# A change to a kernel

A Trainium2 kernel in raw Bass. Each change is traced through the code before it is run; then its result is given, and at the end why.

## The kernel

This version passes the check below. Parts that the changes do not touch are left out, as marked.

~~~python
from contextlib import ExitStack
import concourse.bass as bass
import numpy as np
from concourse import mybir
ALU = mybir.AluOpType
ACT = mybir.ActivationFunctionType
AX = mybir.AxisListType
F32 = mybir.dt.float32
F32R = mybir.dt.float32r
I32 = mybir.dt.int32
U32 = mybir.dt.uint32
P = 128
D = 512
KC = D // P
B, S = 2, 2048
T = B * S
TILES = T // P
# ... lines 18 to 27 left out
E, TOPK, NG, TOPG, EPG = 32, 6, 4, 2, 8
# ... lines 29 to 34 left out
MINT = 4
MAXT = T * TOPK // P + E * MINT
NIDS = 4
IDROW = MAXT // NIDS
# ... lines 39 to 46 left out
def mask_table():
# ... lines 48 to 54 left out
    rows = [row(0, True), row(1, False), row(2, False), row(4, True)]
    return np.where(np.stack(rows), 0.0, NEG).astype(np.float32)
# ... lines 57 to 63 left out
    def sem(name):
        sems.append(nc.alloc_semaphore(name))
        return sems[-1]
    sb = lambda name, shape, dt=F32: ctx.enter_context(nc.sbuf_tensor(name, shape, dt))
# ... lines 68 to 71 left out
def mm3(pe, out, lhs, rhs, first, last, **kw):
    pe.matmul(out, lhs[0], rhs[1], start=first, stop=False, **kw)
# ... lines 74 to 76 left out
    def __init__(self, eng, sem, base=0):
        self.eng, self.sem, self.base, self.n = eng, sem, base, 0
# ... lines 79 to 83 left out
def at(ap, i):
    rest = " ".join("bcdefg"[:len(ap.shape) - 1])
    first = rest.split()[0]
    return ap[bass.ds(i, 1)].rearrange(f"a {rest} -> (a {first}) {' '.join(rest.split()[1:])}")
def rstd_chain(dve, c, mv, r, tmp):
# ... lines 89 to 94 left out
    c(dve.tensor_scalar(tmp[:, :], tmp[:, :], -0.5, 1.5, ALU.mult, ALU.add))
# ... lines 96 to 98 left out
def phase_front(nc, env):
    ctx, sb, ps, sem = scope(nc)
# ... lines 101 to 105 left out
    xn_v = env.xn_d[0:T, :].rearrange("(g j p) d -> g p j d", p=P, j=GT)
    v_v = env.v_d.rearrange("(g j p) d -> g p j d", p=P, j=GT)
    with ctx:
# ... lines 109 to 119 left out
        wg = [sb(f"f_wg{h}", [P, KC, E], F32R) for h in range(2)]
# ... lines 121 to 128 left out
        x_in = [sem(f"f_x_in{i}") for i in range(2)]
# ... lines 130 to 140 left out
        weights = [
# ... lines 142 to 145 left out
            (env.gate_w.rearrange("(c p) n -> p c n", p=P), wg, KC, E),
# ... lines 147 to 161 left out
        def _(sp):
# ... lines 163 to 166 left out
            for b in range(2):
                sp.dma_start(x_sb[b][:, :, :], x_v[b]).then_inc(x_in[b], 16)
            def group(g, b, tok, more):
                pick = (lambda d: d[g]) if isinstance(g, int) else (lambda d: at(d, g))
                sp.wait_ge(normed, g + 3)
                sp.dma_start(pick(xn_v), xn[b][:, :, :]).then_inc(xn_out[b], 16)
                if more:
                    sp.dma_start(x_sb[b][:, :, :], at(x_v, g + 2)).then_inc(x_in[b], 16)
# ... lines 175 to 185 left out
            with sp.Fori(0, GROUPS // 2 - 1) as gp:
                for b in range(2):
                    group(2 * gp + b, b, bass.ds((2 * gp + b) * G, G), True)
# ... lines 189 to 191 left out
        def _(pool):
# ... lines 193 to 196 left out
            with pool.Fori(0, GROUPS // 2) as gp:
                for b in range(2):
                    pool.wait_ge(xn_out[b], 16 * gp + 16)
                    pool.sem_inc(xn_free, 1)
                    pool.wait_ge(st_out[b], 112 * gp + 112)
                    pool.sem_inc(st_free, 1)
        @block.scalar
        def _(act):
# ... lines 205 to 220 left out
            with act.Fori(0, GROUPS // 2 - 1) as gp:
# ... lines 222 to 226 left out
        def _(dve):
            dve.sem_inc(normed, 2)
            dve.sem_inc(xn_free, 2)
            dve.sem_inc(st_free, 2)
            dve.sem_inc(lo_done, RING)
# ... lines 232 to 235 left out
            class Norm:
# ... lines 237 to 239 left out
                def stats(self, j):
                    if j == 0:
                        dve.wait_ge(x_in[self.b], 16 * self.gp + 16)
                    self.c(dve.bn_stats(st[:, j, :], x_sb[self.b][:, j, :]))
                def variance(self):
# ... lines 245 to 249 left out
                    dve.tensor_scalar(var[:, :], mv[:, :, 1], EPS, None, ALU.add).then_inc(var_ready, 1)
# ... lines 251 to 268 left out
            def lo(g, b, n=None):
                for j in range(ITEMS):
                    if j == 4:
                        dve.wait_ge(full, g * ITEMS + j + 1)
                        dve.tensor_copy(env.logits[:, bass.ds(g * GT, GT), :],
                                        psum(b, j)[:, 0:GT * E].rearrange("p (j e) -> p j e", e=E))\
# ... lines 275 to 294 left out
            with dve.Fori(0, GROUPS // 2 - 1) as gp:
# ... lines 296 to 300 left out
        def _(pe):
            pe.wait_ge(id_step, 2)
            pe.wait_ge(w_used, len(weights))
            with pe.Fori(0, GROUPS // 2) as gp:
                for b in range(2):
# ... lines 306 to 319 left out
                    for j in range(GT):
                        for c in range(KC):
                            ins = mm3(pe, o[:, j * E:(j + 1) * E], x2(c, slice(j * P, j * P + P)),
# ... lines 323 to 335 left out
                    pe.wait_ge(lo_done, g * ITEMS + 6 + RING)
                    for m in range(4):
                        o = out(10 + m)
                        ins = mm3(pe, o[:, :], [wk[h][:, 0, m * P:(m + 1) * P] for h in range(2)],
                                  [lat[h][:, :] for h in range(2)], True, True)
                        ins.then_inc(full, 1)
                    for j in range(GT):
                        o = out(14 + j)
                        ins = mm3(pe, o[:, :], [lat[h][:, j * P:(j + 1) * P] for h in range(2)],
                                  [wv[h][:, 0, :] for h in range(2)], True, True)
                        ins.then_inc(full, 1)
def phase_route(nc, env, first_loads, first_built, first_split):
    ctx, sb, ps, sem = scope(nc)
    TE = TILES * E
    with ctx:
        lc = sb("r_lc", [P, TILES, NG, EPG])
        gmax = sb("r_gmax", [P, TILES, NG])
        cmp = sb("r_cmp", [P, TILES, NG])
        rank = sb("r_rank", [P, TILES, NG])
        v8 = sb("r_v8", [P, TILES, 8])
        i8 = sb("r_i8", [P, TILES, 8], U32)
        i8f = sb("r_i8f", [P, TILES, 8])
        ex = sb("r_ex", [P, TILES, TOPK])
        wsum = sb("r_wsum", [P, TILES])
        eid = sb("r_eid", [P, E])
        hot = [sb(f"r_hot{k}", [P, TILES, E]) for k in range(TOPK)]
        hit = sb("r_hit", [P, TILES, E])
        before = sb("r_before", [P, P])
        ones = sb("r_ones", [P, P])
        one_row = sb("r_one_row", [P, TE])
        cnt = sb("r_cnt", [P, E, TILES])
        run = sb("r_run", [P, E, TILES])
        start = sb("r_start", [P, E])
        tot = sb("r_tot", [P, E])
        nt_i = sb("r_nt_i", [P, E], I32)
        nt_s = sb("r_nt_s", [P, E], I32)
        nt = sb("r_nt", [P, E])
        last = sb("r_last", [P, E])
        base = sb("r_base", [P, E])
        pos = sb("r_pos", [P, TILES, E])
# ... lines 376 to 381 stand in the diff
        pc = ps("r_pc", [P, 2, 512])
        dve_step, c_ready, e_in, e_out = sem("r_dve"), sem("r_c"), sem("r_e_in"), sem("r_e_out")
        hits, counted, zeroed = sem("r_hits"), sem("r_counted"), sem("r_zeroed")
        block = ctx.enter_context(nc.Block())
        te = lambda t: t.rearrange("p t e -> p (t e)")
        @block.gpsimd
        def _(pool):
            c = Chain(pool, c_ready)
            c(pool.iota(eid[:, :], [[1, E]], base=0, channel_multiplier=0,
                        allow_small_or_imprecise_dtypes=True))
            c(pool.iota(env.tokid[:, :], [[P, TILES]], base=0, channel_multiplier=1,
                        allow_small_or_imprecise_dtypes=True))
            c(pool.memset(ones[:, :], 1.0))
            c(pool.memset(one_row[:, :], 1.0))
            c(pool.memset(spare[:, :, 1], 0.0))
            c(pool.iota(spare[:, :, 0], [[1, P]], base=T, channel_multiplier=0,
                        allow_small_or_imprecise_dtypes=True))
            c(pool.memset(before[:, :], 1.0))
            c(pool.memset(zrow[:, :], 0.0))
            c.wait()
            c(pool.affine_select(out=before[:, :], in_=before[:, :], compare_op=ALU.is_gt, fill=0.0,
                                 base=0, pattern=[[1, P]], channel_multiplier=-1))
            first_built(pool)
        @block.sync
        def _(sp):
            first_loads(sp)
            sp.wait_ge(c_ready, 9)
            rows = env.ids_d.rearrange("(h r n) a -> h r (n a)", n=P, h=NIDS)
            for h in range(NIDS):
                sp.dma_start(rows[h], spare[:, :, :].rearrange("r n a -> r (n a)")).then_inc(zeroed, 16)
            sums = env.acc_d.rearrange("(i p) d -> p i d", p=P)
            for i in range(0, TILES + 1, 11):
                sp.dma_start(sums[:, i:i + 11, :], zrow[:, :].unsqueeze(1).to_broadcast([P, 11, D])).then_inc(zeroed, 16)
            sp.dma_start(env.xn_d[T:T + P, :], zrow[:, :]).then_inc(zeroed, 16)
            sp.wait_ge(zeroed, 16 * (NIDS + 4))
        @block.scalar
        def _(act):
            first_split(act)
            act.wait_ge(e_in, 1)
# ... lines 421 to 431 left out
        def _(dve):
            c = Chain(dve, dve_step)
            def do(ins):
                c(ins)
                c.wait()
# ... lines 437 to 440 left out
            for h in range(NG):
                for lo, hi, op in ((0, h, ALU.is_gt), (h + 1, NG, ALU.is_ge)):
# ... lines 443 to 447 left out
                    do(dve.tensor_tensor(rank[:, :, lo:hi], rank[:, :, lo:hi], cmp[:, :, lo:hi], ALU.add))
            do(dve.tensor_scalar(rank[:, :, :], rank[:, :, :], TOPG - 0.5, NEG, ALU.is_gt, ALU.mult))
            do(dve.tensor_tensor(lc[:, :, :, :], lc[:, :, :, :],
                                 rank[:, :, :].unsqueeze(3).to_broadcast([P, TILES, NG, EPG]), ALU.add))
            flat = lc[:, :, :, :].rearrange("p t g e -> p t (g e)")
            for t in range(TILES):
                c(dve.max(v8[:, t, :], flat[:, t, :]))
            c.wait()
            for t in range(TILES):
                ins = dve.max_index(i8[:, t, :], v8[:, t, :], flat[:, t, :])
                c(ins)
            c.wait()
            dve.sem_inc(e_in, 1)
            do(dve.tensor_copy(i8f[:, :, :], i8[:, :, :]))
            dve.wait_ge(c_ready, 9)
            for k in range(TOPK):
                c(dve.tensor_tensor(hot[k][:, :, :], i8f[:, :, k:k + 1].to_broadcast([P, TILES, E]),
                                    eid[:, :].unsqueeze(1).to_broadcast([P, TILES, E]), ALU.is_equal))
            c.wait()
            do(dve.tensor_tensor(hit[:, :, :], hot[0][:, :, :], hot[1][:, :, :], ALU.add))
            for k in range(2, TOPK):
                do(dve.tensor_tensor(hit[:, :, :], hit[:, :, :], hot[k][:, :, :], ALU.add))
            dve.sem_inc(hits, 1)
            dve.wait_ge(e_out, 1)
            do(dve.tensor_scalar(ex[:, :, :], ex[:, :, :], 1.0, None, ALU.add))
            do(dve.reciprocal(ex[:, :, :], ex[:, :, :]))
            do(dve.tensor_reduce(wsum[:, :], ex[:, :, :], AX.X, ALU.add))
            do(dve.reciprocal(wsum[:, :], wsum[:, :]))
            do(dve.tensor_tensor(env.wexp[:, :, :], ex[:, :, :],
                                 wsum[:, :].unsqueeze(2).to_broadcast([P, TILES, TOPK]), ALU.mult))
            dve.wait_ge(counted, 1)
            do(dve.tensor_copy(cnt[:, :, :].rearrange("p e t -> p t e"),
                               pc[:, :, :].rearrange("p h (t e) -> p (h t) e", e=E)))
            do(dve.tensor_tensor_scan(run[:, :, :].rearrange("p e t -> p (e t)"), one_row[:, :],
                                      cnt[:, :, :].rearrange("p e t -> p (e t)"), 0.0, ALU.mult, ALU.add))
            c(dve.memset(start[:, 0:1], 0.0))
            do(dve.tensor_copy(start[:, 1:E], run[:, 0:E - 1, TILES - 1]))
            do(dve.tensor_tensor(tot[:, :], run[:, :, TILES - 1], start[:, :], ALU.subtract))
            do(dve.tensor_scalar(nt_i[:, :], tot[:, :], float(P - 1), None, ALU.add))
            do(dve.tensor_scalar(nt_s[:, :], nt_i[:, :], 7, None, ALU.logical_shift_right))
            do(dve.tensor_scalar(nt[:, :], nt_s[:, :], float(MINT), None, ALU.max))
            do(dve.tensor_tensor_scan(last[:, :], one_row[:, 0:E], nt[:, :], 0.0, ALU.mult, ALU.add))
# ... lines 490 to 496 stand in the diff
            do(dve.tensor_tensor(pos[:, :, :].rearrange("p t e -> p e t"), run[:, :, :],
                                 base[:, :].unsqueeze(2).to_broadcast([P, E, TILES]), ALU.add))
            do(dve.tensor_tensor(te(pos[:, :, :]), te(pos[:, :, :]),
                                 pr[:, :, :].rearrange("p h n -> p (h n)"), ALU.add))
# ... lines 501 to 507 stand in the diff
    QR = 3
    N = TILES * NH
    HH = NH // 2
    GH = 4
    NGR = NH // GH
    KW = PERSIST + P
    W = 2 * P + PERSIST
    ST = 3 * HD
    LAG = 5
    SR = 3
    PR = 3
    TR = 8
    CH = (0, P + PERSIST)
    ON_ACT = (1, 3, 5)
    ON_DVE = tuple(p for p in range(HH) if p not in ON_ACT)
    with ctx:
        qs = [sb(f"a_q{i}", [ST, NH, P], F32R) for i in range(QR)]
        ks = sb("a_k", [ST, R, NH, KW], F32R)
        vb = [sb(f"a_v{i}", [P, NH, HD]) for i in range(R)]
        kp = sb("a_kp", [ST, B, NH, PERSIST], F32R)
        vd = sb("a_vd", [P, B, 2, HD])
        vp = [sb(f"a_vp{i}", [P, 2, HH, HD]) for i in range(B)]
        sel = sb("a_sel", [NH, NGR, GH, HD])
        mask = [sb(f"a_mask{i}", [P, W]) for i in range(4)]
        rl = [sb(f"a_rl{i}", [P, P]) for i in range(2)]
        wo = [sb(f"a_wo{h}", [P, KC, D], F32R) for h in range(2)]
        wraw = env.raw_gu0[:, :, :, :].rearrange("p c a m -> p (c a m)")[:, 0:KC * D].rearrange("p (c n) -> p c n", c=KC)
        k_once, v_once, mask_in, wo_in = sem("a_k_once"), sem("a_v_once"), sem("a_mask_in"), sem("a_wo_in")
        cleared, vp_low, pers_ready = sem("a_cleared"), sem("a_vp_low"), sem("a_pers_ready")
        raw_cleared = sem("a_raw_cleared")
        wo_hi, wo_split = sem("a_wo_hi"), sem("a_wo_split")
        q_in = [sem(f"a_q_in{i}") for i in range(QR)]
        kv_in = [sem(f"a_kv_in{i}") for i in range(R)]
        s_full, s_used, p_ready, pp_ready = sem("a_s_full"), sem("a_s_used"), sem("a_p_ready"), sem("a_pp_ready")
        pT_full, pT_act, pT_dve, pv_done = sem("a_pT_full"), sem("a_pT_act"), sem("a_pT_dve"), sem("a_pv_done")
        rl_ready, x_full, x_out, pers_done = sem("a_rl_ready"), sem("a_x_full"), sem("a_x_out"), sem("a_pers_done")
        spread_full, r_ready, o_ready = sem("a_spread_full"), sem("a_r_ready"), sem("a_o_ready")
        o_hi, o_split, y_full, y_ready = sem("a_o_hi"), sem("a_o_split"), sem("a_y_full"), sem("a_y_ready")
        y_out = [sem(f"a_y_out{i}") for i in range(2)]
# ... lines 547 to 634 left out
        slot6 = [sb(f"a_slot6{i}", [P, TOPK], I32) for i in range(2)]
# ... lines 636 to 664 left out
        def _(pool):
            def gather(u, half):
                pool.wait_ge(p_ready, u * NH + (half + 1) * HH)
                if u:
                    pool.wait_ge(x_full, u)
                pool.tensor_copy(pp[half][:, :].rearrange("p (h k) -> p h k", h=HH), pr[half][:, :, P:P + PERSIST])\
                    .then_inc(pp_ready, 1)
            def scatter(u, ks_):
                for k in ks_:
                    pool.indirect_dma_start(
                        env.ids_d, bass.IndirectOffsetOnAxis(ap=slot6[u % 2][:, k:k + 1].bitcast(U32), axis=0),
                        pair[u % 2][:, k, :], None).then_inc(scat[u % 2], 16)
            for u in range(TILES):
                gather(u, 0)
                if u >= 2:
                    pool.wait_ge(scat[u % 2], 16 * TOPK * (u // 2))
                pool.tensor_copy(slot6[u % 2][:, :], env.slot_i[:, u, :]).then_inc(copied, 1)
# ... lines 682 to 685 left out
                gather(u, 1)
# ... lines 687 to 861 left out
        def _(dve):
            dve.wait_ge(mask_in, 64)
            def top(s):
# ... lines 865 to 870 left out
                dve.tensor_tensor_reduce(out=sm[s % SR][:, :], in0=psS[s % SR][:, PERSIST:2 * KW], in1=m[:, :],
                                         scale=-SCALE, scalar=3.0e38, op0=ALU.add, op1=ALU.min,
# ... lines 873 to 884 left out
                    dve.wait_ge(x_full, u - 1)
                dve.reciprocal(rl[u % 2][:, 0:NH], rs[u % 2][:, :]).then_inc(rl_ready, 1)
            def divide(u):
                dve.wait_ge(pers_done, u + 1)
                dve.wait_ge(r_ready, u + 1)
                if u:
                    dve.wait_ge(o_split, u)
                dve.tensor_tensor(o[:, :, :], psO[:, :, :], rb[:, :, :], ALU.mult).then_inc(o_ready, 1)
            def out_lo(u):
                dve.wait_ge(o_hi, u + 1)
                dve.tensor_tensor(oT[1][:, :, :], o[:, :, :], f(oT[0][:, :, :]), ALU.subtract)\
                   .then_inc(o_split, 1)
            def finish(u):
                if u >= 2:
                    dve.wait_ge(y_out[u % 2], 16 * (u // 2))
                dve.wait_ge(y_full, u + 1)
                dve.tensor_copy(y[u % 2][:, :], psXY[:, :]).then_inc(y_ready, 1)
            dve.wait_ge(wo_hi, 1)
            dve.tensor_tensor(wo[1][:, :, :], wraw[:, :, :], f(wo[0][:, :, :]), ALU.subtract).then_inc(wo_split, 1)
            for s in range(SR):
                top(s)
            for s in STEPS:
                if s + SR < N:
                    top(s + SR)
                if (u := tile_of(s, X_AT - 3)) is not None:
                    invert(u)
                if s < N:
                    copy_out(s)
                if (u := tile_of(s, X_AT + 4)) is not None:
                    divide(u)
                if (u := tile_of(s, X_AT + 5)) is not None:
                    out_lo(u)
                if (u := tile_of(s, X_AT + 12)) is not None:
                    finish(u)
def phase_experts(nc, env):
    ctx, sb, ps, sem = scope(nc, (env.w0_in,))
    with ctx:
        raw_gu = [env.raw_gu0, sb("e_rawgu1", [P, KC, 2, M])]
        raw_d = [env.raw_d0, sb("e_rawd1", [P, MC, D])]
# ... lines 924 to 932 stand in the diff
        hv = sb("e_h", [P, M])
        hT = [sb(f"e_hT{h}", [P, MC, P], F32R) for h in range(2)]
        y = sb("e_y", [P, D])
        yw = sb("e_yw", [P, D])
        psX = ps("e_psX", [P, KC, P])
        psH = ps("e_psH", [P, MC, P])
        psG = ps("e_psG", [P, D])
        psU = ps("e_psU", [P, D])
        psY = ps("e_psY", [P, D])
        pt = ps("t_pt", [P, NIDS, 2, P])
        CR = 3
        done = lambda i: i + 1 + CR
        cleared, passed, begun = sem("e_cleared"), sem("e_passed"), sem("e_begun")
# ... lines 946 to 952 stand in the diff
        y_full, y_ready, y_free, y_out = sem("e_y_full"), sem("e_y_ready"), sem("e_y_free"), sem("e_y_out")
        ws_ready, to_ready, yw_ready = sem("e_ws_ready"), sem("e_to_ready"), sem("e_yw_ready")
        block = ctx.enter_context(nc.Block())
        def first_of(eng, e, most=MAXT, least=0):
            e = slice(e, e + 1) if isinstance(e, int) else bass.ds(e, 1)
            return eng.value_load(env.first[0:1, e], min_val=least, max_val=most)
        def experts(eng, begin, tile, split, load, finish):
            def one(e, half, b, start=None):
                first = isinstance(start, int)
                if start is None:
                    start = first_of(eng, e, MAXT - MINT)
                end = []
                begin(e)
                for j in range(3):
                    def part():
                        if j == 1:
                            end.append(first_of(eng, e + 1))
                        if not (isinstance(e, int) and e == E - 1):
                            split(e + 1, half + b, 1 - b, start, j)
                    tile(start + j, b, b if j == 2 else None if first else 1 - b, j, part)
                with eng.Fori(start + 3, end[0]) as i:
                    tile(i, b, b, 2, lambda: None)
                if not (isinstance(e, int) and e + 3 >= E):
                    load(e + 3, 1 - b)
                return end[0]
            load(0, 0)
            load(1, 1)
            for j in range(3):
                split(0, 0, 0, None, j)
            load(2, 0)
            one(0, 0, 0, 0)
            with eng.Fori(0, E // 2 - 2) as ep:
                end = one(2 * ep + 1, ep, 1)
                one(2 * ep + 2, ep + 1, 0, end)
            end = None
            for e in range(E - 3, E):
                end = one(e, e // 2, e % 2, end)
            finish(end, 1)
        nothing = lambda *_: None
        @block.gpsimd
        def _(pool):
# ... lines 994 to 1008 stand in the diff
                pool.tensor_copy(ws[:, :], env.wslot[:, one(i)]).then_inc(ws_ready, 1)
            def add(i):
                if not isinstance(i, int) or i:
                    pool.wait_ge(y_out, 16 * i)
                    pool.sem_inc(y_free, 1)
                pool.tensor_copy(to[:, :], env.ids[:, one(i)]).then_inc(to_ready, 1)
                pool.wait_ge(yw_ready, done(i))
                pool.wait_ge(to_ready, i + 1)
                pool.sem_inc(passed, 1)
                pool.indirect_dma_start(env.acc_d, bass.IndirectOffsetOnAxis(ap=to[:, :].bitcast(U32), axis=0),
# ... lines 1019 to 1030 stand in the diff
                add(end + k)
# ... lines 1032 to 1037 stand in the diff
            for h in range(NIDS):
                sp.dma_start(pairs[h][:, :, :].rearrange("r n a -> r (n a)"), rows[h]).then_inc(ids_in, 16)
            sp.wait_ge(cleared, 1)
            def part_of(e, b, part):
                wgt = lambda w: w[e] if isinstance(e, int) else at(w, e)
                if part < 2:
                    w = (env.w_gate, env.w_up)[part]
                    sp.dma_start(raw_gu[b][:, :, part, :], wgt(w).rearrange("(c p) m -> p c m", p=P)).then_inc(w_in[b], 16)
                else:
                    sp.dma_start(raw_d[b][:, 0:MC - 1, :],
                                 wgt(env.w_down)[0:2 * P, :].rearrange("(c p) n -> p c n", p=P)).then_inc(w_in[b], 16)
                    sp.dma_start(raw_d[b][0:MR, MC - 1, :], wgt(env.w_down)[2 * P:M, :]).then_inc(w_in[b], 16)
            def load(e, b):
                if isinstance(e, int) and e == 1:
                    for part in range(3):
                        part_of(e, b, part)
            def ahead(e, half, b, start, part):
                if start is None or isinstance(e, int) and e + 1 >= E:
                    return
                if part == 0:
                    sp.wait_ge(w_split, e)
                    sp.sem_inc(begun, 1)
                sp.wait_ge(xT_full, done(start + part))
                sp.sem_inc(begun, 1)
                part_of(e + 1, 1 - b, part)
            def tile(i, b, old, j, part):
                part()
            def finish(n, b):
                sp.dma_start(env.gu_raw0[:, :], env.wgu0[:, 0:2 * KC * P]).then_inc(env.gu0_in, 16)
                for h in range(2):
                    sp.dma_start(f(env.x0[h][:, :, :]), env.xT_d[h, 0]).then_inc(env.x0_in, 16)
            experts(sp, nothing, tile, ahead, load, finish)
        @block.tensor
        def _(pe):
            def turn_h(i):
                pe.wait_ge(h_ready, done(i))
                pe.wait_ge(hT_split, done(i - 1))
                for c in range(MC):
                    k = P if c < MC - 1 else MR
                    ins = pe.transpose(psH[0:k, c, :], hv[:, c * P:c * P + k], env.ident[:, :])
                ins.then_inc(hT_full, 1)
            def down(i, b):
                pe.wait_ge(hT_split, done(i))
                pe.wait_ge(y_ready, done(i - 1))
                for c in range(MC):
                    k = P if c < MC - 1 else MR
                    ins = mm3(pe, psY[:, :], [hT[h][0:k, c, :] for h in range(2)],
# ... lines 1085 to 1091 stand in the diff
                ins.then_inc(xT_full, 1)
                if old is not None:
                    down(i - 2, old)
                if old is not None or j:
                    turn_h(i - 1)
                part()
                pe.wait_ge(xT_split, done(i))
                pe.wait_ge(h_ready, done(i - 1))
                for a, dst in ((0, psG), (1, psU)):
                    for c in range(KC):
                        ins = mm3(pe, dst[:, 0:M], [xT[h][:, c, :] for h in range(2)],
                                  [gu[b][h][:, c, a, :] for h in range(2)], c == 0, c == KC - 1)
                ins.then_inc(gu_full, 1)
            def finish(n, b):
                down(n - 2, b)
                turn_h(n - 1)
                down(n - 1, b)
            pe.wait_ge(ids_in, 16 * NIDS)
            for h in range(NIDS):
                for a in range(2):
                    ins = pe.transpose(pt[:, h, a, 0:IDROW], pairs[h][:, :, a], env.ident[0:IDROW, 0:IDROW])
            ins.then_inc(ids_full, 1)
            experts(pe, lambda e: pe.wait_ge(w_split, e + 1), tile, nothing, nothing, finish)
        @block.scalar
        def _(act):
            def split(e, half, b, start, part):
                if part == 0:
                    act.wait_ge(w_in[b], 64 * (half + 1))
                if part < 2:
                    c = slice(2 * part, 2 * part + 2)
                    act.activation(gu[b][0][:, c, :, :], raw_gu[b][:, c, :, :], ACT.Copy).then_inc(w_hi, 1)
                else:
                    if start is not None:
                        act.wait_ge(y_full, done(start - 1))
                    act.activation(wd[b][0][:, :, :], raw_d[b][:, :, :], ACT.Copy).then_inc(w_hi, 1)
            def hi_h(i):
                act.wait_ge(y_full, done(i - 1))
                act.wait_ge(hT_full, done(i))
                act.activation(hT[0][:, :, :], psH[:, :, :], ACT.Copy).then_inc(hT_hi, 1)
            def weigh(i):
                act.wait_ge(y_free, done(i - 1))
                act.wait_ge(y_ready, done(i))
                act.wait_ge(ws_ready, done(i))
                act.activation(yw[:, :], y[:, :], ACT.Copy, scale=ws[:, 0:1]).then_inc(yw_ready, 1)
            def tile(i, b, old, j, part):
                act.wait_ge(gu_full, done(i - 1))
                act.wait_ge(xT_full, done(i))
# ... lines 1139 to 1144 left out
                act.wait_ge(gu_full, done(i))
                act.wait_ge(h_ready, done(i - 1))
# ... lines 1147 to 1153 left out
        def _(dve):
            for s in (xT_full, xT_hi, xT_split, gu_full, sg_ready, h_ready, hT_full, hT_hi, hT_split,
                      y_full, y_ready, y_free, ws_ready, yw_ready):
                dve.sem_inc(s, CR)
            dve.memset(psH[:, :, :], 0.0)
            def split(e, half, b, start, part):
                dve.wait_ge(w_hi, 3 * e + part + 1)
                if start is None and part == 2:
                    dve.wait_ge(ids_full, 1)
                    for h in range(NIDS):
                        cols = slice(h * IDROW, (h + 1) * IDROW)
                        dve.tensor_copy(env.ids[:, cols], pt[:, h, 0, 0:IDROW]).then_inc(listed, 1)
# ... lines 1166 to 1173 left out
            def lo_h(i):
                dve.wait_ge(hT_hi, done(i))
                dve.tensor_tensor(hT[1][:, :, :], psH[:, :, :], f(hT[0][:, :, :]), ALU.subtract).then_inc(hT_split, 1)
            def out(i):
                dve.wait_ge(yw_ready, done(i - 1))
                dve.wait_ge(y_full, done(i))
                dve.tensor_copy(y[:, :], psY[:, :]).then_inc(y_ready, 1)
            def tile(i, b, old, j, part):
                dve.wait_ge(xT_hi, done(i))
# ... lines 1183 to 1188 left out
                dve.wait_ge(sg_ready, done(i))
                dve.wait_ge(hT_full, done(i - 1))
# ... lines 1191 to 1196 left out
def phase_mix(nc, env):
    ctx, sb, ps, sem = scope(nc, (env.x0_in, env.gu0_in))
# ... lines 1199 to 1204 left out
    with ctx:
# ... lines 1206 to 1245 left out
        x2_in = [env.x0_in, sem("b_x2_in1")]
# ... lines 1247 to 1251 left out
        acc_in, s_loaded, x_in = sem("c_acc_in"), sem("c_s_in"), sem("c_x_in")
# ... lines 1253 to 1282 left out
        def tile_at(g, rel, first):
            j, rest = divmod(rel - first, 4)
            return GT * g + j if rest == 0 and 0 <= j < GT else None
        @block.sync
        def _(sp):
# ... lines 1288 to 1303 left out
            for g, k, after in steps():
                if g is not None:
# ... lines 1306 to 1319 left out
                    if g == 1 and k == 0:
                        sp.wait_ge(f_full, TURN + KC)
                        sp.wait_ge(i_split, KC)
                        sp.dma_start(x1[:, :, :], groups(env.x)[0]).then_inc(x_in, 16)
# ... lines 1324 to 1327 left out
                for n, rel in after:
# ... lines 1329 to 1332 left out
                    if n + 1 < GROUPS and rel == 15:
                        sp.wait_ge(x1_out, 16 * (n + 1))
                        sp.wait_ge(xn_ready, GT * (n + 1))
                        sp.dma_start(x1[:, :, :], groups(env.x)[n + 1]).then_inc(x_in, 16)
        @block.gpsimd
        def _(pool):
            def rotate(t):
# ... lines 1340 to 1352 left out
                pool.tensor_tensor(rc[:, :, :], rc[:, :, :], rs[:, :, :, :].rearrange("p a i o -> p a (i o)"), ALU.add)\
# ... lines 1354 to 1610 left out
        def _(dve):
# ... lines 1612 to 1634 left out
            def sums(g):
                dve.wait_ge(d_done, NB * (g + 1))
                dve.wait_ge(acc_in, 16 * (g + 1))
                for j in range(GT):
                    dve.tensor_tensor(acc[:, j, :], psY[j][:, :], acc[:, j, :], ALU.add).then_inc(summed, 1)
            def residual(t):
                g, j = divmod(t, GT)
                dve.wait_ge(g_ready, t + 1)
                if j == 0:
                    dve.wait_ge(s_loaded, 16 * (g + 1))
                    dve.wait_ge(x_in, 16 * (g + 1))
                c(dve.tensor_tensor(s_in[:, j, :], s_in[:, j, :], acc[:, j, :], ALU.mult))
                c.wait()
                dve.tensor_tensor(x1[:, j, :], s_in[:, j, :], x1[:, j, :], ALU.add).then_inc(x1_ready, 1)
                dve.wait_ge(x1_ready, t + 1)
                c(dve.bn_stats(st[:, j, :], x1[:, j, :]))
            def variance(g):
# ... lines 1652 to 1655 left out
                dve.tensor_scalar(var[:, :], mv[:, :, 1], EPS, None, ALU.add).then_inc(var_ready, 1)
            def newton(v, r, t):
# ... lines 1658 to 1663 left out
                c(dve.tensor_scalar(t, t, -0.5, 1.5, ALU.mult, ALU.add))
                c.wait()
                return dve.tensor_tensor(r, r, t, ALU.mult)
            def deviation(g):
# ... lines 1668 to 1676 left out
                dve.tensor_scalar(var2[:, :], var2[:, :], EPS, None, ALU.add).then_inc(var2_ready, 1)
# ... lines 1678 to 1684 left out
            def keys(t, a):
# ... lines 1686 to 1693 left out
                dve.scalar_tensor_tensor(kv[t % 2][:, a, :], psK[:, :], env.stat[:, t, 2:3], env.bkv[:, a, :],
                                         ALU.mult, ALU.add).then_inc(kv_ready, 1)
# ... lines 1696 to 1701 left out
            def weigh(total, factor, k):
                dve.wait_ge(w_in[k], 16)
                rows = w[k]
                if k == 0:
                    return c(dve.tensor_scalar(total, rows, factor[:, k:k + 1], None, ALU.mult))
                c.wait()
                return dve.scalar_tensor_tensor(total, rows, factor[:, k:k + 1], total, ALU.mult, ALU.add)
# ... lines 1709 to 1717 left out
            def fold(k):
# ... lines 1719 to 1723 left out
                if 5 <= k <= 8:
# ... lines 1725 to 1732 left out
                    else:
                        c.wait()
                        dve.tensor_tensor(tb[0:1], tb[0:1], brow, ALU.add).then_inc(tb_ready, 1)
# ... lines 1736 to 1787 left out
def phase_last(nc, env):
    ctx, sb, ps, sem = scope(nc)
# ... lines 1790 to 1793 left out
    with ctx:
# ... lines 1795 to 1818 left out
        rows = sb("m_rows", [TILES, P])
# ... lines 1820 to 1873 left out
        def _(sp):
# ... lines 1875 to 1896 left out
            for g, k, _ in steps():
# ... lines 1898 to 1919 left out
                if k == 36:
                    if g == 0:
                        sp.wait_ge(p_used, number["comb",] + 1)
                        sp.dma_start(env.comb_d, rows[:, :]).then_inc(comb_out, 16)
# ... lines 1924 to 2072 left out
        def _(dve):
            c = Chain(dve, step)
            def do(ins):
                c(ins)
                c.wait()
# ... lines 2078 to 2101 left out
            def similarity():
                do(dve.tensor_reduce(a[:, :, :], env.aparts[:, :, :].rearrange("p (b t) k -> p b k t", b=B), AX.X, ALU.add))
                do(dve.tensor_scalar(a[:, :, :], a[:, :, :], 0.5, 0.5, ALU.mult, ALU.add))
# ... lines 2105 to 2114 left out
            def combine():
                dve.wait_ge(exped, 1)
                do(dve.tensor_scalar(w0[:, :], e[:, :], 1.0, None, ALU.add))
                do(dve.reciprocal(w0[:, :], w0[:, :]))
                do(dve.tensor_tensor(e[:, :], e[:, :], w0[:, :], ALU.mult))
                dve.tensor_tensor(comb[:, :], e[:, :], w0[:, :], ALU.add).then_inc(combined, 1)
            def projected(u):
# ... lines 2122 to 2126 left out
                dve.scalar_tensor_tensor(res[:, j, :], bank(u)[:, :], env.stat[:, t, 2:3], cb[:, :], ALU.mult, ALU.add)\
# ... lines 2128 to 2130 left out
                dve.tensor_tensor(res[:, j, :], res[:, j, :], xn[t % 2][:, :], ALU.add).then_inc(xn_used, 1)
            def finish(t):
# ... lines 2133 to 2136 left out
                dve.tensor_tensor(res[:, j, :], res[:, j, :], x1[:, j, :], ALU.add).then_inc(res_ready, 1)
# ... lines 2138 to 2141 left out
            for g, k, before in steps():
# ... lines 2143 to 2160 left out
                    combine()
                if (u := use_at(g, k, "matrix")) is not None:
                    dve.wait_ge(m_hi, KC * u[1] + u[2] + 1)
                    dve.tensor_tensor(m2[1][:, u[2], :], bank(u)[:, :], f(m2[0][:, u[2], :]), ALU.subtract)\
                       .then_inc(p_used, 1)
                if (u := use_at(g, k, "bias")) is not None:
                    dve.wait_ge(p_full, number[u] + 1)
                    dve.tensor_copy(cb[:, :], bank(u)[:, :]).then_inc(p_used, 1)
                if (u := use_at(g, k, "comb")) is not None:
                    dve.wait_ge(p_full, number[u] + 1)
                    dve.tensor_copy(rows[:, :], bank(u)[0:TILES, 0:P]).then_inc(p_used, 1)
                if (u := use_at(g, k, "tile")) is not None:
                    projected(u)
def program(nc, env):
    dram = lambda name, shape, dt=F32: nc.dram_tensor(name, shape, dt, kind="Internal").ap()
    env.xn_d = dram("xn_d", [T + P, D])
    env.qk_d = dram("qk_d", [2, 2, D, T])
    env.v_d = dram("v_d", [T, NH * HD])
    env.xT_d = dram("xT_d", [2, GROUPS, P, KC, G])
    env.ids_d = dram("ids_d", [MAXT * P, 2])
    env.s_d = dram("s_d", [T, D])
    env.acc_d = dram("acc_d", [T + P, D])
    env.x1_d = dram("x1_d", [T, D])
    env.xT1_d = dram("xT1_d", [2, TILES, P, KC, P])
    env.wqT_d = dram("wqT_d", [P, KC, D + P])
    env.comb_d = dram("comb_d", [TILES, P])
    ctx = ExitStack()
    with ctx:
        sb = lambda name, shape, dt=F32: ctx.enter_context(nc.sbuf_tensor(name, shape, dt))
        env.ident = sb("ident", [P, P])
        env.stat = sb("stat", [P, TILES, 3])
        env.aparts = sb("aparts", [P, GROUPS, KC])
        env.logits1 = sb("logits1", [P, TILES, NROUTED])
        with ExitStack() as early:
            sbe = lambda name, shape, dt=F32: early.enter_context(nc.sbuf_tensor(name, shape, dt))
            env.x0 = [sbe(f"b_x0{h}", [P, KC, G], F32R) for h in range(2)]
            env.gu_raw0 = sbe("b_gu_raw0", [P, 2 * KC * P])
            env.x0_in, env.gu0_in = nc.alloc_semaphore("b_x2_in0"), nc.alloc_semaphore("b_gu_in0")
            with ExitStack() as routed:
# ... lines 2200 to 2206 stand in the diff
                env.tokid = sb0("tokid", [P, TILES])
                phase_front(nc, env)
                env.raw_gu0 = sb0("e_rawgu0", [P, KC, 2, M])
                env.raw_d0 = sb0("e_rawd0", [P, MC, D])
                env.w0_in = nc.alloc_semaphore("e_w_in0")
                phase_attend(nc, env)
                phase_experts(nc, env)
            with ExitStack() as similar:
                sb0 = lambda name, shape, dt=F32: similar.enter_context(nc.sbuf_tensor(name, shape, dt))
                env.wkv1 = [sb0(f"wkv1{h}", [P, KC, 2, D], F32R) for h in range(2)]
                env.bkv = sb0("bkv", [P, 2, D])
                phase_mix(nc, env)
        phase_last(nc, env)
_INS = ["x", "Wq", "Wkv", "Wk", "Wv", "Wo", "gate_w", "w_gate", "w_up", "w_down", "wgu0", "down0", "mask",
        "W_in", "b_in", "W_out", "b_out", "gamma", "beta", "router_w", "wgu1", "down1", "trig"]
def rotation_table():
    inv = (np.float32(1.0) / np.float32(10000.0) ** (np.arange(0, 2 * RH, 2, dtype=np.float32) / np.float32(2 * RH)))
    ang = np.arange(S, dtype=np.float32)[:, None] * inv.astype(np.float32)[None, :]
    cos, sin = np.cos(ang), np.sin(ang)
    tab = np.stack([np.repeat(cos, 2, 1), np.stack([-sin, sin], -1).reshape(S, 2 * RH)], 1)
    return np.tile(tab.reshape(BT, P, 2, 2 * RH), (B, 1, 1, 1)).astype(np.float32)
def kernel(**inputs):
    import concourse.bacc as bacc
    from concourse.bass_utils import run_bass_kernel_spmd
    a = {k: np.asarray(v) for k, v in inputs.items()}
    kcols = lambda w: w.reshape(KC, P, -1).transpose(1, 0, 2)
    laid = {
        "x": a["L0_attn_x"].reshape(T, D),
        "gate_w": a["L0_ffn_gate_w"],
        "wgu0": np.concatenate([np.stack([kcols(a["L0_ffn_sw_gate"]), kcols(a["L0_ffn_sw_up"])], 2)[..., m * P:(m + 1) * P]
                                .reshape(P, -1) for m in range(SHB)], 1),
        "down0": a["L0_ffn_sw_down"],
        "mask": mask_table(),
        "gamma": a["L1_attn_gamma"].reshape(KC, P).T,
        "beta": a["L1_attn_beta"].reshape(KC, P).T,
        "router_w": a["L1_ffn_router_weight"].T,
        "wgu1": np.stack([np.concatenate([a[f"L1_ffn_sh_{w}"], a[f"L1_ffn_r_{w}"]], 0).T
                          .reshape(KC, P, FB, P).transpose(2, 1, 0, 3) for w in ("gate", "up")], 3),
        "down1": np.concatenate([a["L1_ffn_sh_down"].T, a["L1_ffn_r_down"].T], 0),
# ... lines 2246 to 2254 left out
    env, arrays, aps = Env(), {}, {}
# ... lines 2256 to 2259 left out
    env.out = nc.dram_tensor("out", (T, D), F32, kind="ExternalOutput").ap()
    env.x, env.Wq, env.Wkv, env.Wk, env.Wv, env.Wo = (aps[n] for n in _INS[:6])
    env.gate_w, env.w_gate, env.w_up, env.w_down, env.wgu0, env.down0, env.mask = (aps[n] for n in _INS[6:13])
    env.W_in, env.b_in, env.W_out, env.b_out, env.gamma, env.beta = (aps[n] for n in _INS[13:19])
    env.router_w, env.wgu1, env.down1, env.trig = (aps[n] for n in _INS[19:])
# ... lines 2265 to 2267 left out
~~~

## The check

Each version is built for the chip and then run in the instruction-level simulator with its race detector on. The run must end, and the outputs must be finite and agree with the reference within bounds. A version can fail by a data race, a semaphore race, a deadlock, NaN or inf, wrong values, a read of memory that it has not written, or a refusal by the build. The simulator fills memory that was never written with NaN and refuses most reads of bytes that still belong to an earlier tile. The race detector takes semaphore waits and drains, with what follows from them, as order. Queue order serves between TensorE's matmuls and transposes, except in the row-tile case below; on another engine it does not order a compute instruction's write after an earlier compute instruction's read, whatever the distance. It also counts as data races, when nothing orders them, two engines on one PSUM bank and 32-partition quadrant, reads included; two matmuls from different row tiles of one tiling mode into one bank and quadrant; and two Pool instructions in which different Q7 cores both read or both write the same 16 partitions, the cores being counted from each operand's start partition. A wait on an engine's compute instruction covers its earlier compute instructions. Most reads of SBUF or PSUM bytes last written under another tensor's name are refused, padding included.

## Change 1, to the kernel above

~~~diff
--- before.py
+++ after.py
@@ -376,6 +376,7 @@
         prod = sb("r_prod", [P, TILES, E])
         slot = sb("r_slot", [P, TILES, TOPK])
         first_f = sb("r_first_f", [P, E + 2])
+        mid_i, odd_i = (sb("r_" + n, [P, 1], I32) for n in ("mid_i", "odd_i"))
         spare = sb("r_spare", [IDROW, P, 2])
         zrow = env.gu_raw0[:, 0:D]
         pr = ps("r_pr", [P, 2, 512])
@@ -490,7 +491,7 @@
             c(dve.memset(first_f[:, 0:1], 0.0))
             c(dve.tensor_copy(first_f[:, 1:E + 1], last[:, :]))
             do(dve.tensor_scalar(first_f[:, E + 1:E + 2], last[:, E - 1:E], -3.0, None, ALU.add))
-            c(dve.tensor_copy(env.first[:, :], first_f[:, :]))
+            c(dve.tensor_copy(env.first[:, 0:E + 2], first_f[:, :]))
             do(dve.tensor_scalar(base[:, :], first_f[:, 0:E], float(P), None, ALU.mult))
             do(dve.tensor_tensor(base[:, :], base[:, :], start[:, :], ALU.subtract))
             do(dve.tensor_tensor(run[:, :, :], run[:, :, :], cnt[:, :, :], ALU.subtract))
@@ -501,7 +502,11 @@
             for k in range(TOPK):
                 do(dve.tensor_tensor(prod[:, :, :], pos[:, :, :], hot[k][:, :, :], ALU.mult))
                 do(dve.tensor_reduce(slot[:, :, k], prod[:, :, :], AX.X, ALU.add))
-            do(dve.tensor_copy(env.slot_i[:, :, :], slot[:, :, :]))
+            c(dve.tensor_copy(env.slot_i[:, :, :], slot[:, :, :]))
+            do(dve.tensor_scalar(mid_i[:, :], first_f[:, E + 1:E + 2], -2.0, None, ALU.add))
+            c(dve.tensor_scalar(env.first[:, E + 2:E + 3], mid_i[:, :], 1, None, ALU.logical_shift_right))
+            do(dve.tensor_scalar(odd_i[:, :], mid_i[:, :], 1, None, ALU.bitwise_and))
+            do(dve.tensor_scalar(env.first[:, E + 3:E + 4], odd_i[:, :], 1.0, None, ALU.add))
 def phase_attend(nc, env):
     ctx, sb, ps, sem = scope(nc)
     R = 4
@@ -924,9 +929,10 @@
         pairs = [sb(f"t_ids{i}", [IDROW, P, 2]) for i in range(NIDS)]
         gu = [[sb(f"e_gu{i}{h}", [P, KC, 2, M], F32R) for h in range(2)] for i in range(2)]
         wd = [[sb(f"e_wd{i}{h}", [P, MC, D], F32R) for h in range(2)] for i in range(2)]
-        idx = sb("e_idx", [P, 1], I32)
+        idx = [sb(f"e_idx{i}", [P, 1], I32) for i in range(3)]
         to = sb("e_to", [P, 1], I32)
         ws = sb("e_ws", [P, 1])
+        xs = [sb(f"e_xs{i}", [P, D]) for i in range(2)]
         xg = sb("e_xg", [P, D])
         xT = [sb(f"e_xT{h}", [P, KC, P], F32R) for h in range(2)]
         sg = sb("e_sg", [P, M])
@@ -946,7 +952,8 @@
         w_in = [env.w0_in, sem("e_w_in1")]
         ids_in, ids_full, listed = sem("t_ids_in"), sem("t_ids_full"), sem("t_listed")
         w_hi, w_split = sem("e_w_hi"), sem("e_w_split")
-        idx_ready, x_in = sem("e_idx_ready"), sem("e_x_in")
+        idx_ready, x0_in, xg_ready = sem("e_idx_ready"), sem("e_x0_in"), sem("e_xg_ready")
+        xs_in = [sem(f"e_xs_in{i}") for i in range(2)]
         xT_full, xT_hi, xT_split = sem("e_xT_full"), sem("e_xT_hi"), sem("e_xT_split")
         gu_full, sg_ready, h_ready = sem("e_gu_full"), sem("e_sg_ready"), sem("e_h_ready")
         hT_full, hT_hi, hT_split = sem("e_hT_full"), sem("e_hT_hi"), sem("e_hT_split")
@@ -994,15 +1001,22 @@
             pool.memset(raw_d[1][:, :, :], 0.0).then_inc(cleared, 1)
             end = first_of(pool, E + 1, MAXT - 3, E * MINT - 3)
             one = lambda i: slice(i, i + 1) if isinstance(i, int) else bass.ds(i, 1)
-            def gather(i):
+            def gather(i, rows, landed, k, again=0):
+                pool.tensor_copy(idx[k][:, :], env.ids[:, one(i)]).then_inc(idx_ready, 1)
+                pool.wait_ge(idx_ready, i + 1 + again)
+                pool.sem_inc(passed, 1)
+                pool.indirect_dma_start(rows[:, :], None, env.xn_d,
+                                        bass.IndirectOffsetOnAxis(ap=idx[k][:, :].bitcast(U32), axis=0))\
+                    .then_inc(landed, 16)
+            def pass_on(i, b, n, ahead=2):
+                pool.wait_ge(xs_in[b], 16 * n)
+                pool.sem_inc(passed, 1)
                 pool.wait_ge(xT_full, done(i - 1))
                 pool.sem_inc(passed, 1)
-                pool.tensor_copy(idx[:, :], env.ids[:, one(i)]).then_inc(idx_ready, 1)
-                pool.wait_ge(idx_ready, i + 1)
+                pool.tensor_copy(xg[:, :], xs[b][:, :]).then_inc(xg_ready, 1)
+                pool.wait_ge(xg_ready, i)
                 pool.sem_inc(passed, 1)
-                pool.indirect_dma_start(xg[:, :], None, env.xn_d,
-                                        bass.IndirectOffsetOnAxis(ap=idx[:, :].bitcast(U32), axis=0))\
-                    .then_inc(x_in, 16)
+                gather(i + ahead, xs[b], xs_in[b], b, 2 - ahead)
             def weight(i):
                 pool.wait_ge(yw_ready, done(i - 1))
                 pool.sem_inc(passed, 1)
@@ -1019,12 +1033,25 @@
                                         yw[:, :], None, compute_op=ALU.add).then_inc(y_out, 16)
             pool.wait_ge(listed, 2 * NIDS)
             weight(0)
-            for i in range(4):
-                gather(i)
+            gather(0, xg, x0_in, 2)
+            gather(1, xs[1], xs_in[1], 1)
+            gather(2, xs[0], xs_in[0], 0)
+            pairs_of = first_of(pool, E + 2, (MAXT - 10) // 2, (E * MINT - 5) // 2)
+            over = first_of(pool, E + 3, 2, 1)
+            pass_on(1, 1, 1)
+            pass_on(2, 0, 1)
+            pass_on(3, 1, 2)
             add(0)
             weight(1)
-            with pool.Fori(1, end) as i:
-                gather(i + 3)
+            with pool.Fori(0, pairs_of) as r:
+                for b in range(2):
+                    i = 2 * r + 1 + b
+                    pass_on(i + 3, b, r + 2 + b)
+                    add(i)
+                    weight(i + 1)
+            with pool.Fori(0, over) as r:
+                i = 2 * pairs_of + 1 + r
+                pass_on(i + 3, 0, pairs_of + 2 + r, 1)
                 add(i)
                 weight(i + 1)
             for k in range(3):
@@ -1032,6 +1059,10 @@
                 if k < 2:
                     weight(end + k + 1)
             pool.wait_ge(y_out, 16 * end + 48)
+            pool.wait_ge(xs_in[0], 16 * (pairs_of + over) + 32)
+            pool.sem_inc(passed, 1)
+            pool.wait_ge(xs_in[1], 16 * pairs_of + 48)
+            pool.sem_inc(passed, 1)
         @block.sync
         def _(sp):
             rows = env.ids_d.rearrange("(h r n) a -> h r (n a)", n=P, h=NIDS)
@@ -1085,7 +1116,10 @@
                               [wd[b][h][0:k, c, :] for h in range(2)], c == 0, c == MC - 1)
                 ins.then_inc(y_full, 1)
             def tile(i, b, old, j, part):
-                pe.wait_ge(x_in, 16 * i + 16)
+                if isinstance(i, int) and i == 0:
+                    pe.wait_ge(x0_in, 16)
+                else:
+                    pe.wait_ge(xg_ready, i)
                 pe.wait_ge(xT_split, done(i - 1))
                 for c in range(KC):
                     ins = pe.transpose(psX[:, c, :], xg[:, c * P:(c + 1) * P], env.ident[:, :])
@@ -2200,7 +2234,7 @@
                 sb0 = lambda name, shape, dt=F32: routed.enter_context(nc.sbuf_tensor(name, shape, dt))
                 env.ids = sb0("ids", [P, MAXT], I32)
                 env.wslot = sb0("wslot", [P, MAXT])
-                env.first = sb0("first", [P, E + 2], I32)
+                env.first = sb0("first", [P, E + 4], I32)
                 env.logits = sb0("logits", [P, TILES, E])
                 env.slot_i = sb0("slot_i", [P, TILES, TOPK], I32)
                 env.wexp = sb0("wexp", [P, TILES, TOPK])
~~~

### Trace

**Step 1. The hunks.**
1. Route: new int32 tiles `mid_i`, `odd_i`, [P, 1].
2. Route: the copy into `env.first` is limited to columns 0:E+2.
3. Route end: the `slot_i` copy becomes `c(...)`. Four VectorE instructions write `mid_i`, `first[:, E+2]`, `odd_i`, `first[:, E+3]`.
4. Experts: `idx` becomes three tiles; new `xs[0]`, `xs[1]`, [P, D].
5. Semaphores: `x_in` is replaced by `x0_in`, `xg_ready`, `xs_in[0..1]`.
6. Pool: `gather` takes destination, semaphore and index tile, and loses the `xT_full` wait. New `pass_on` copies `xs[b]` to `xg`.
7. Pool: new prologue, a loop over pairs, a tail loop of `over` trips.
8. Pool: final waits on `xs_in`.
9. PE: tile 0 waits on `x0_in`, the others on `xg_ready`.
10. `env.first` grows to E+4 columns.

**Step 2. The route arithmetic.** Let n = `last[E-1]`, so `end` = n − 3. Then `mid_i` = n − 5, `pairs_of` = (n − 5) >> 1, and `over` = ((n − 5) & 1) + 1. The old loop ran i = 1 … end − 1, which is n − 4 trips. The new loops run 2·pairs_of + over trips. For n = 200 this is 194 + 2 = 196, and for n = 201 it is 196 + 1 = 197. Both equal n − 4.

Ordering: `first_f` was waited on long before. `mid_i` is written under `do` before both readers. The last `do` waits on the chain and covers the `slot_i` copy and the column E+2 write. The shift and the AND have int32 input and output, and the Trainium skill (DVE: scalar operands, raw-bit mode) states that logical shifts and AND are exact with a raw immediate. Columns E+2 and E+3 are written under the name `first` before the experts phase reads them.

**Step 3. The load bounds.** MAXT = 4096·6/128 + 32·4 = 320. The declared range of `pairs_of` is (128 − 5)//2 = 61 to (320 − 10)//2 = 155. Does 155 cover the largest n? Each `nt` is at most max(4, ceil(tot/128)), and each `tot` sums to 192 tiles in all. An expert padded to 4 adds at most 4 above tot/128, but an expert that holds tokens adds less. A token picks six distinct experts, so `tot` is at most 4096 and at least six experts hold tokens. With six full experts n = 192 + 26·4 = 296. Spreading tokens only lowers the padding, so n stays below 316 and (n − 5)>>1 ≤ 155.

Static column bound on `env.ids`: in the pair loop, r ≤ 154 gives i ≤ 310 and a gathered column i + 5 ≤ 315. In the tail, i ≤ 312 and the column is i + 4 ≤ 316. Both lie below 320.

**Step 4. `idx_ready` counts.** Gathers 0, 1, 2 wait for 1, 2, 3. `pass_on(1)`, `(2)`, `(3)` gather columns 3, 4, 5 and wait for 4, 5, 6. The pair loop gathers 2r + 6 + b, ending at 2p + 5 with p = `pairs_of`, so the count is 2p + 6. Tail r = 0 calls `pass_on(2p+4, 0, p+2, 1)`, which gathers column 2p + 5 with `again` = 1 and waits for 2p + 7. That is the count after this copy. Tail r = 1 gathers 2p + 6 and waits for 2p + 8, again exact.

**Step 5. Which rows reach `xg`.** `xs[1]` receives tiles 1, 3, 5, … and `xs[0]` receives 2, 4, 6, …. Trip r passes 2r + 4 from `xs[0]` and 2r + 5 from `xs[1]`, which matches the parity. After the loop `xs[0]` holds 2p + 4 and `xs[1]` holds 2p + 5. Tail r = 0 passes 2p + 4 and refills `xs[0]` with 2p + 5. Tail r = 1 passes 2p + 5 from `xs[0]`, which is right.

With `over` = 1, n = 2p + 5 and the last tile is 2p + 4. With `over` = 2, n = 2p + 6 and the last tile is 2p + 5. So every tile up to n − 1 is passed once.

The surplus gathers read column n. All MAXT columns of `env.ids` are filled from `pt`, and `ids_d` was prefilled from `spare` with rows T … T + 127, which are the zeroed rows of `xn_d` [T + P, D]. The surplus rows are valid and never used.

**Step 6. `xs_in` counts.** `xs_in[0]`: tile 2 is DMA 1 and tile 4 is DMA 2, so tile 2r + 4 is DMA r + 2, and the wait is 16·(r + 2). `xs_in[1]`: tile 2r + 5 is DMA r + 3, and n = r + 2 + 1 agrees. The tail waits for p + 2 and then p + 3, as issued.

Can different increments meet one of these waits? Each gather into `xs[b]` is issued only after the wait for the previous full count on `xs_in[b]`. One DMA at most is in flight per `xs_in` semaphore, as the Trainium skill (DMA: Bandwidth & Descriptors) advises. Final totals are p + 2 + over for `xs_in[0]` and p + 3 for `xs_in[1]`, equal to `16 * (pairs_of + over) + 32` and `16 * pairs_of + 48`.

**Step 7. Data hazards.**
- Write of `xg` by the copy against the PE transposes of tile i − 1: `pool.wait_ge(xT_full, done(i - 1))` waits for i + 3, which is the 3 credits plus i tiles. For i = 1 this is 4, after tile 0, and tile 0 itself waited on `x0_in`, so the DMA into `xg` is covered as well.
- PE read of `xg`: `xg_ready` reaches i on the copy of `pass_on(i)`. Pool waits for the same value before the next increment, and the next increment follows PE's `xT_full`.
- Gather into `xs[b]` against the copy that reads it: `pool.wait_ge(xg_ready, i)` stands between them.
- Overwrite of `idx[b]` against the earlier DMA that read it: that DMA signals `xs_in[b]`, which is waited on at the head of `pass_on`. `idx[2]` is used once.
- All Pool operands start at partition 0 with 128 partitions, so each Q7 core keeps its own 16.

**Step 8. PE's branch on tile 0.** `one(0, 0, 0, 0)` passes `start` = 0 as an int, so i = 0 takes `x0_in`. Tiles 1 and 2 are ints and wait on `xg_ready`. Later values of i are register values and take the second branch.

**Step 9. Deadlock.** `pass_on(i)` stands where `gather(i)` stood, with the same `xT_full` wait: three in the prologue before `add(0)`, then one before each `add` in the loops. The added waits depend only on Pool's own copies and on DMAs already issued. The epilogue `add(end + k)` follows i = 2p + over = n − 4 = end − 1, so the sequence of adds is unbroken.

**Step 10. Space and registers.** Growth is 4 KiB per partition for `xs` plus a few words, and three more semaphores. The sizes M and MC are left out, so the SBUF total cannot be formed. Pool holds two more loaded values and larger loop bodies. The Trainium skill does not say how many registers a sequencer has.

**Step 11. Forecast.** Counts, parity and final totals agree for both values of `over`, and no unordered access was found. The riskiest new access is the gather that refills `xs[b]` just after Pool's copy read it. It is closed by `pool.wait_ge(xg_ready, i)`. The remaining risk is a build refusal over SBUF space or register expressions, which the printed lines do not show. The version is expected to pass.

Verdict before the run: it passes the check (chance of passing: 66 in 100).

### Result

The version passed the check. It also gave the right result on a Trainium2 chip.

## Why change 1 passed

A near version failed with a data race:

~~~text
RaceCondition: Single-core race (core 0)
WRITE(e_idx) without proper synchronization with prior op READ(e_idx) that updates e_x0_in to 16, but this WRITE only waited on e_x0_in >= 0 since its last clear or decrement (536 increments before that are not counted).
Prior Instruction I-12240 :  PL DMACopy out=[dt.float32@e_xg_set:[[512, 128], [1, 512]]] in=[dt.float32@xn_d_set:[[512, 4224], [1, 512]], dt.uint32@e_idx_set:[[1, 128], [1, 1]], R[Pool_last_index_12238]] queue=qPoolDynamic mode=Copy oob_is_err=True cce_op=AluOpType.bypass single_packet=False ant_dge_precooked=False  update:S[e_x0_in]+=16
[cut]
~~~

From that version to this one (the hunks that bear on the fault; 3 others are left out):

~~~diff
--- before.py
+++ after.py
@@ -929,5 +930,5 @@
         gu = [[sb(f"e_gu{i}{h}", [P, KC, 2, M], F32R) for h in range(2)] for i in range(2)]
         wd = [[sb(f"e_wd{i}{h}", [P, MC, D], F32R) for h in range(2)] for i in range(2)]
-        idx = sb("e_idx", [P, 1], I32)
+        idx = [sb(f"e_idx{i}", [P, 1], I32) for i in range(3)]
         to = sb("e_to", [P, 1], I32)
         ws = sb("e_ws", [P, 1])
@@ -1001,12 +1002,12 @@
             end = first_of(pool, E + 1, MAXT - 3, E * MINT - 3)
             one = lambda i: slice(i, i + 1) if isinstance(i, int) else bass.ds(i, 1)
-            def gather(i, rows, landed):
-                pool.tensor_copy(idx[:, :], env.ids[:, one(i)]).then_inc(idx_ready, 1)
-                pool.wait_ge(idx_ready, i + 1)
+            def gather(i, rows, landed, k, again=0):
+                pool.tensor_copy(idx[k][:, :], env.ids[:, one(i)]).then_inc(idx_ready, 1)
+                pool.wait_ge(idx_ready, i + 1 + again)
                 pool.sem_inc(passed, 1)
                 pool.indirect_dma_start(rows[:, :], None, env.xn_d,
-                                        bass.IndirectOffsetOnAxis(ap=idx[:, :].bitcast(U32), axis=0))\
+                                        bass.IndirectOffsetOnAxis(ap=idx[k][:, :].bitcast(U32), axis=0))\
                     .then_inc(landed, 16)
-            def pass_on(i, b, n):
+            def pass_on(i, b, n, ahead=2):
                 pool.wait_ge(xs_in[b], 16 * n)
                 pool.sem_inc(passed, 1)
@@ -1016,5 +1017,5 @@
                 pool.wait_ge(xg_ready, i)
                 pool.sem_inc(passed, 1)
-                gather(i + 2, xs[b], xs_in[b])
+                gather(i + ahead, xs[b], xs_in[b], b, 2 - ahead)
             def weight(i):
                 pool.wait_ge(yw_ready, done(i - 1))
@@ -1033,9 +1034,9 @@
             pool.wait_ge(listed, 2 * NIDS)
             weight(0)
-            gather(0, xg, x0_in)
-            gather(1, xs[1], xs_in[1])
-            gather(2, xs[0], xs_in[0])
-            pairs_of = first_of(pool, E + 2, (MAXT - 8) // 2, (E * MINT - 4) // 2)
-            over = first_of(pool, E + 3, 1)
+            gather(0, xg, x0_in, 2)
+            gather(1, xs[1], xs_in[1], 1)
+            gather(2, xs[0], xs_in[0], 0)
+            pairs_of = first_of(pool, E + 2, (MAXT - 10) // 2, (E * MINT - 5) // 2)
+            over = first_of(pool, E + 3, 2, 1)
             pass_on(1, 1, 1)
             pass_on(2, 0, 1)
~~~

The weakest place was the index tile, which Pool writes and an indirect DMA then reads. The deciding rule comes from the check, which takes waits and drains as order: on Pool, queue order does not put a compute instruction's write after an earlier DMA's read of the same bytes; a wait or an explicit drain must. The Trainium skill (DMA: Bandwidth & Descriptors) likewise gives the completion semaphore as the order an author has over a DMA.

Before the change, one `idx` was safe: `gather` began with `pool.wait_ge(xT_full, done(i - 1))`, and PE raised `xT_full` only after waiting on the previous gather's `x_in`. The change moves that wait out of `gather`, and the prologue issues three gathers back to back.

The near version kept one `e_idx`. I-12240 is the DMA of `gather(0, xg, x0_in)`: it reads `e_idx` and raises `e_x0_in` to 16. The message is cut before it names the write, which had waited only on `e_x0_in >= 0`. In the printed code the next write of `e_idx` is the copy in `gather(1, xs[1], xs_in[1])`, with no wait on `x0_in` before it. No chip run of that version is shown.

Here the prologue uses `idx[2]`, `idx[1]` and `idx[0]`, one per DMA, and `idx[2]` is never rewritten. Each later write of `idx[b]` comes through `pass_on`, behind `pool.wait_ge(xs_in[b], 16 * n)`, the full count of the DMA that last read `idx[b]`.

The trace in hindsight. The forecast was right. Step 7 decided it: `idx[b]` is rewritten only behind the `xs_in[b]` wait, and `idx[2]` is used once. Step 11 ranked the `xs[b]` refill riskiest; the near run failed on the index tile.

Step 3, "Spreading tokens only lowers the padding", is false: seven loaded experts can take 198 tiles, plus 25·4, so n = 298 against 296. The bound 155 still holds.

Step 5, "The surplus gathers read column n", is false for `over` = 2: the unused gather into `xs[1]` reads 2p + 5 = n − 1.

Step 10 rested on left-out sizes; the build settles space and registers.

To carry over. When a change issues indirect gathers ahead and moves a wait out of the gather, check the index tile as well as the destination. Each rewrite of an index tile by Pool needs an explicit Pool drain or a wait that covers the full completion count of the DMA that last read it, in the prologue too.
